# A change to a kernel

A Trainium2 kernel in Tile. Each change is traced through the code before it is run; then its result is given, and at the end why.

## The inputs

From the reference program:

~~~python
kernel_name = 'mk_adaln_d2_jaxref_r8_508d01'
~~~

The reference program's inputs, by name, type and shape:

~~~text
L0_attn_x: float32 [32, 256, 128]
L0_attn_Wq: float32 [128, 128]
L0_attn_bq: float32 [128]
L0_attn_Wk: float32 [128, 128]
L0_attn_bk: float32 [128]
L0_attn_Wv: float32 [128, 128]
L0_attn_bv: float32 [128]
L0_attn_Wo: float32 [128, 128]
L0_attn_bo: float32 [128]
L0_attn_slopes: float32 [16]
L0_ffn_router_weight: float32 [128, 16]
L0_ffn_gate_up_proj: float32 [16, 128, 128]
L0_ffn_gate_up_proj_bias: float32 [16, 128]
L0_ffn_down_proj: float32 [16, 64, 128]
L0_ffn_down_proj_bias: float32 [16, 128]
L0_c: float32 [32, 128]
L0_wmod: float32 [128, 768]
L1_attn_W_query: float32 [16, 128, 8]
L1_attn_W_key: float32 [16, 128, 8]
L1_attn_W_val: float32 [16, 128, 8]
L1_attn_W_out: float32 [16, 8, 128]
L1_ffn_router_w: float32 [16, 128]
L1_ffn_Wg: float32 [16, 128, 64]
L1_ffn_Wu: float32 [16, 128, 64]
L1_ffn_Wd: float32 [16, 64, 128]
L1_ffn_Sg: float32 [128, 256]
L1_ffn_Su: float32 [128, 256]
L1_ffn_Sd: float32 [256, 128]
L1_ffn_shared_gate_w: float32 [128, 1]
L1_c: float32 [32, 128]
L1_wmod: float32 [128, 768]
~~~

## The kernel

This version passes the check below. Parts that the changes do not touch are left out, as marked.

~~~python
import math
from contextlib import ExitStack
import concourse.bass as bass
import concourse.tile as tile
from concourse import mybir
from concourse.masks import make_identity
from concourse._compat import with_exitstack
F32 = mybir.dt.float32
U32 = mybir.dt.uint32
I32 = mybir.dt.int32
AF = mybir.ActivationFunctionType
ALU = mybir.AluOpType
AX = mybir.AxisListType
PSUM = bass.MemoryType.PSUM
B, S, D = 32, 256, 128
H, HD = 16, 8
E, FI, FS = 16, 64, 256
EPS = 1e-5
P = 128
CB = 2
CT = CB * S
NT = CT // P
NCHUNK = B // CB
NQ = S // P
G, J, R = 2, 8, 16
ST, A, W = 4, 2, 32
R_ROW, R_COL = HD, HD + 1
# ... lines 28 to 34 stand in the diff
        self.k = k
        self.first, self.end = GROUPS[k]
        self.l = self.first // NCHUNK
        self.tokens = (self.end - self.first) * CT
        self.stride = self.tokens + P
        self.rows = E * self.stride + P
        self.tiles = 2 * self.tokens // P + E
        self.batches = self.tiles // NT
HR = D + 1
H_W = D
TILES = 2 * 8 * CT // P + E
# ... lines 46 to 48 left out
def two_layers(
    ctx: ExitStack,
    tc: tile.TileContext,
    x: bass.AP,
    cT0: bass.AP,
    cT1: bass.AP,
    wmod0: bass.AP,
    wmod1: bass.AP,
    vecs: bass.AP,
    bv: bass.AP,
    sel: bass.AP,
    wq0: bass.AP,
    wk0: bass.AP,
    wv0: bass.AP,
    wo0: bass.AP,
    wr0: bass.AP,
    wg0: bass.AP,
    wu0: bass.AP,
    wd0: bass.AP,
    bd0: bass.AP,
    wq1: bass.AP,
    wk1: bass.AP,
    wv1: bass.AP,
    wo1: bass.AP,
    wr1: bass.AP,
    wg1: bass.AP,
    wu1: bass.AP,
    wd1: bass.AP,
    sg1: bass.AP,
    su1: bass.AP,
    sd1: bass.AP,
    out: bass.AP,
):
    nc = tc.nc
    scale = 1.0 / math.sqrt(HD)
    et = mybir.EngineType
    const = ctx.enter_context(tc.tile_pool(name="const", bufs=1))
    work = ctx.enter_context(tc.tile_pool(name="work", bufs=2))
    once = ctx.enter_context(tc.tile_pool(name="once", bufs=1))
    small = ctx.enter_context(tc.tile_pool(name="small", bufs=2))
    expp = ctx.enter_context(tc.tile_pool(name="expp", bufs=4))
    psc = ctx.enter_context(tc.tile_pool(name="psc", bufs=1, space=PSUM))
    ppv = ctx.enter_context(tc.tile_pool(name="ppv", bufs=1, space=PSUM))
    mm = ctx.enter_context(tc.tile_pool(name="pmm", bufs=1, space=PSUM))
    pe_ = ctx.enter_context(tc.tile_pool(name="pex", bufs=1, space=PSUM))
    dram = ctx.enter_context(tc.tile_pool(name="dram", bufs=1, space=bass.MemoryType.DRAM))
    groups = [Group(k) for k in range(len(GROUPS))]
    hs = [dram.tile([g.rows, HR], F32, tag=f"hs{g.k}", name=f"hs{g.k}") for g in groups]
    ys = [dram.tile([P * g.tiles, D], F32, tag=f"ys{g.k}", name=f"ys{g.k}") for g in groups]
    rows = [dram.tile([B, 7 * D], F32, tag=f"rows{l}", name=f"rows{l}") for l in range(2)]
    bgt = dram.tile([E, 2, FI], F32, tag="bgt", name="bgt")
    ctx.enter_context(
        tc.manual_schedule(engines={et.PE, et.Activation, et.DVE, et.Pool, et.SP})
    )
    early, behind_, late = {}, {}, {}
    def plan(at, where_, f, *args):
        where_.setdefault(at, []).append((f, args))
# ... lines 106 to 111 left out
    def loaded_at(step, name, src, shape):
        t = place_for(name, shape)
        plan(step, early, nc.sync.dma_start, t, src)
# ... lines 115 to 117 left out
    wms_ = once.tile([P, E, 2 * FI], F32, tag="wgu", name="wms").rearrange("p e n -> p (e n)")
# ... lines 119 to 127 left out
    xs.append(loaded("x1", x_rows(1), [P, NT, D]))
    for c in range(2, NCHUNK):
        xs.append(loaded_at(16 * (c - 2) - 7, f"x{c}", x_rows(c), [P, NT, D]))
    wo = [loaded_at(-9, "wo0", wo0, [P, D])]
    bvc = loaded_at(-9, "bvc", bv.rearrange("(p n) -> p n", n=1), [P, 1])
    plan(-8, early, nc.sync.dma_start, wms[0][:, 2 * D :], wmod0[:, 2 * D :])
    wr = [loaded_at(-5, "wr0", wr0, [P, E])]
    plan(-4, early, nc.sync.dma_start, cts[1], cT1)
    plan(-3, early, nc.sync.dma_start, wms[1], wmod1)
    wq.append(loaded_at(40, "wq1", wq1, [P, G * P]))
    wk.append(loaded_at(41, "wk1", wk1, [P, G * P]))
    wv.append(loaded_at(42, "wv1", wv1, [P, D]))
    wo.append(loaded_at(43, "wo1", wo1, [P, D]))
    wr1g = place_for("wr1g", [P, E + 1])
    plan(44, early, nc.sync.dma_start, wr1g[:, :E], wr1)
    wr.append(wr1g)
    sg = loaded_at(45, "sg1", sg1, [P, FS])
    su = loaded_at(46, "su1", su1, [P, FS])
    sd = loaded_at(47, "sd1", sd1, [P, 2, D])
    ident = const.tile([P, P], F32, tag="ident", name="ident")
    make_identity(nc, ident)
    mhalf = const.tile([P, NT], F32, tag="mhalf", name="mhalf")
    nc.gpsimd.memset(mhalf, -0.5)
    pos = once.tile([P, NT, FI], F32, tag="s", name="pos").rearrange("p q n -> p (q n)")
    nc.gpsimd.iota(pos, [[1, S]], base=0, channel_multiplier=0, allow_small_or_imprecise_dtypes=True)
    iota_e = const.tile([P, NT, E], F32, tag="iota_e", name="iota_e")
    vaug = [
        const.tile([P, NT, G * ST, A, W], F32, tag=f"vaug{i}", name=f"vaug{i}") for i in range(2)
    ]
    mpad = [const.tile([P, G, NQ, J, R], F32, tag=f"mpad{i}", name=f"mpad{i}") for i in range(2)]
    bqs = const.tile([P, G], F32, tag="bqs", name="bqs")
    masks = const.tile([P, A], F32, tag="masks", name="masks")
    kones = const.tile([P, A], F32, tag="kones", name="kones")
    chosen = const.tile([P, NCHUNK, NT, 2], F32, tag="chosen", name="chosen")
    rowed = const.tile([P, NCHUNK, 2, NT], F32, tag="rowed", name="rowed")
    kadd = const.tile([P, G, S], F32, tag="kadd", name="kadd")
    ones = const.tile([P, P], F32, tag="ones", name="ones")
    part = const.tile([P, 1], F32, tag="part", name="part")
    below = const.tile([P, P], F32, tag="below", name="below")
    ebase = {
        s_: const.tile([P, NT, E], F32, tag=f"ebase{s_}", name=f"ebase{s_}")
        for s_ in sorted({g.stride for g in groups})
    }
    empty = const.tile([P, HR], F32, tag="empty", name="empty")
    tile0 = const.tile([E, TILES], F32, tag="tile0", name="tile0")
    upto = const.tile([E, E], F32, tag="upto", name="upto")
    aT = const.tile([FI + 1, NT, P], F32, tag="aT", name="aT")
    def constants_1():
# ... lines 176 to 180 left out
        nc.vector.tensor_reduce(
            masks, ident.rearrange("p (j a r) -> p a j r", a=A, r=R), AX.XY, ALU.add
# ... lines 183 to 188 left out
    def constants_2():
        for i in range(2):
            nc.gpsimd.memset(vaug[i], 0.0)
            for a in range(A):
                nc.gpsimd.memset(vaug[i][:, :, :, a, a * R + HD : a * R + HD + 1], 1.0)
    def constants_3():
        nc.gpsimd.iota(part, [[0, 1]], base=0, channel_multiplier=1, allow_small_or_imprecise_dtypes=True)
        nc.gpsimd.memset(ones, 1.0)
        nc.gpsimd.iota(iota_e, [[0, NT], [1, E]], base=0, channel_multiplier=0, allow_small_or_imprecise_dtypes=True)
        nc.gpsimd.memset(empty, 0.0)
        nc.gpsimd.iota(tile0, [[P, TILES]], base=0, channel_multiplier=0, allow_small_or_imprecise_dtypes=True)
        nc.gpsimd.memset(aT[FI : FI + 1], 2.0)
        nc.vector.tensor_scalar(below, pos[:, :P], part, None, ALU.is_gt)
        for s_, t in ebase.items():
            nc.vector.tensor_scalar(t, iota_e, float(s_), None, ALU.mult)
        nc.vector.tensor_scalar(upto, pos[:E, :E], part[:E], None, ALU.is_ge)
        nc.vector.tensor_copy(wr1g[:, E : E + 1], vec[:, V_SG : V_SG + 1])
        for g in groups:
            nc.sync.dma_start(hs[g.k][E * g.stride :, :], empty)
    scattered = [[] for _ in groups]
    returned = [[] for _ in groups]
    def apart(ins, group, kept):
        tc.declare_no_dep(ins.ins, group=group, reason="rows of their own")
        tc.add_to_no_dep_group(group, ins.ins)
        kept.append(ins.ins)
    def behind(ins, kept):
        for k in kept:
            tc.add_manual_dep(
# ... lines 217 to 219 left out
                reason="reads rows of any of them",
            )
    def per_seq(t, i):
        return t[:, i * S : (i + 1) * S]
    def of_seq(t):
        return t.rearrange("p (i n) d -> p i n d", i=CB)
    def wide_row(r):
        return r.unsqueeze(2).to_broadcast([P, CB, NT // CB, D])
    def where(C):
        return divmod(C, NCHUNK)
    def group_of(C):
        return next((g for g in groups if g.first <= C < g.end), None)
    qas, kas, krs, q2s, exs, pvs, cus, ctxs = {}, {}, {}, {}, {}, {}, {}, {}
    xns, hTs, cxs, ps, routes, sts, zts = {}, {}, {}, {}, {}, {}, {}
    gbs, bcs, wogs, hrows, places, slots, yts, cnts = {}, {}, {}, {}, {}, {}, {}, {}
# ... lines 235 to 238 left out
    NU = CHUNKS * CB * G * 4
    AHEAD = 10
    other_homes = []
    def bank(n, name):
        return pe_.tile([P, CT], F32, tag=f"e{n}", name=name)
    def single(name):
        if other_homes:
            return bank(other_homes.pop(0), name)
        return mm.tile([P, CT], F32, tag="mm", name=name)
# ... lines 248 to 267 left out
    def mod_rows(l):
        def pe(p):
            nc.tensor.matmul(p[:B, : 4 * D], acts[l], wms[l][:, 2 * D : 6 * D], start=True, stop=True)
        def others(p):
            r = once.tile([P, NT, P], F32, tag="xT", name=f"r{l}")[:B]
            nc.vector.tensor_copy(r.rearrange("p k d -> p (k d)"), p[:B, : 4 * D])
            nc.vector.tensor_scalar(r[:, 2, :], r[:, 2, :], 1.0, None, ALU.add)
            t = work.tile([P, NT, D], F32, tag="yw", bufs=3, name=f"sgn{l}")[:B]
# ... lines 276 to 282 left out
            nc.sync.dma_start(rows[l][:, 2 * D : 6 * D], r.rearrange("p k d -> p (k d)"))
            if l == 0:
                nc.vector.tensor_tensor(t[:, 3, :], r[:, 0, :], bo_row[0], ALU.mult)
                nc.sync.dma_start(rows[l][:, 6 * D :], t[:, 3, :])
        return (f"rows{l}", pe, others)
    bo_row = []
    def bias_row():
        w = once.tile([P, NT, FI], F32, tag="a", name="wide")
        def before():
            nc.vector.tensor_copy(w[:, 0, :B], bvc.to_broadcast([P, B]))
            nc.vector.tensor_copy(w[:, 1, :B], vec[:, V_BO : V_BO + 1].to_broadcast([P, B]))
        def pe(p):
            nc.tensor.matmul(p[:B, :D], w[:, 0, :B], wo[0], start=True, stop=False)
            nc.tensor.matmul(p[:B, :D], w[:, 1, :B], ident, start=False, stop=True)
        def others(p):
            b_ = once.tile([P, NT, FI], F32, tag="g1", name="bop")[:B].rearrange("p q n -> p (q n)")
            nc.vector.tensor_copy(b_[:, :D], p[:B, :D])
            bo_row.append(b_[:, :D])
        return before, ("bop", pe, others)
    def expert_biases():
        def pe(p):
            nc.tensor.transpose(p[: 2 * NPAIR, :P], vec[:, V_BG : V_BG + 2 * NPAIR], ident)
        def others(p):
            b_ = once.tile([P, NT, FI], F32, tag="s", name="bts")[: 2 * NPAIR]
            b_ = b_.rearrange("p q n -> p (q n)")[:, :P]
            nc.scalar.copy(b_, p[: 2 * NPAIR, :P])
            for n in range(2):
                for a_ in range(2):
                    nc.sync.dma_start(
                        bgt.rearrange("(q a) n i -> a n q i", a=2)[a_, n],
                        b_[n * NPAIR : (n + 1) * NPAIR, a_ * FI : (a_ + 1) * FI],
                    )
        return ("bt", pe, others)
    def stats(C, ab, n):
        l, c = where(C)
        u = f"_{ab}{C}"
# ... lines 319 to 340 left out
    def norm(C, ab, n):
        l, c = where(C)
        u = f"_{ab}{C}"
        if n == 0:
            xns[C, ab] = once.tile([P, NT, D], F32, tag=f"xn{ab}", name=f"xn{u}")
# ... lines 346 to 354 left out
    def turned(xn, u):
        p = single(f"xnT{u}")
        for t in range(NT):
            nc.tensor.transpose(p[:, t * P : (t + 1) * P], xn(t), ident)
# ... lines 359 to 361 left out
    def mod_a(C):
        l, c = where(C)
        hTs[C] = once.tile([P, CT], F32, tag="hT", name=f"hT_a{C}")
# ... lines 365 to 373 left out
    def fetch_rows(C):
        l, c = where(C)
        bcs[C] = work.tile([P, CB, 3, D], F32, tag="bc", name=f"bc_{C}")
        nc.sync.dma_start(
            bcs[C].rearrange("p i k d -> p i (k d)"),
            rows[l][c * CB : (c + 1) * CB, 2 * D : 5 * D].partition_broadcast(P),
        )
        if l == 0:
            gbs[C] = once.tile([P, CB, D], F32, tag="gb", name=f"gb_{C}")
            nc.sync.dma_start(
                gbs[C], rows[l][c * CB : (c + 1) * CB, 6 * D :].partition_broadcast(P)
# ... lines 385 to 391 left out
    def gate_wo(C):
        l, c = where(C)
        wogs[C] = once.tile([P, CB, D], F32, tag="wog", name=f"wog_{C}")
        nc.gpsimd.tensor_tensor(
            wogs[C], wo[l].unsqueeze(1).to_broadcast([P, CB, D]), bcs[C][:, :, 0, :], ALU.mult
        )
    def h_rows(C):
        xn = xns[C, "b"]
        nc.gpsimd.tensor_tensor(of_seq(xn), of_seq(xn), wide_row(bcs[C][:, :, 2, :]), ALU.mult)
        hrows[C] = work.tile([P, NT, 2, HR], F32, tag="hrow", name=f"hrow_{C}")
# ... lines 402 to 407 left out
    def h_twice(C):
        if C == LAST:
            return
        nc.scalar.copy(hrows[C][:, :, 1, :D], hrows[C][:, :, 0, :D])
    def turn_b(C):
        ps["tb", C] = turned(lambda t: hrows[C][:, t, 0, :D], f"_b{C}")
    def keep_h(C):
        hTs[C, "b"] = (
            once.tile([P, CT], F32, tag="kr", name=f"hT_b{C}")
            if C == LAST - 1
            else work.tile([P, CT], F32, tag="hTb", name=f"hT_b{C}")
        )
        nc.scalar.copy(hTs[C, "b"], ps["tb", C])
    def logits(C):
# ... lines 422 to 427 left out
        routes[C] = router(lp, C)
    def route(C):
        if C != LAST:
            next(routes[C])
    everyone = []
    def router(lp, C):
# ... lines 434 to 457 left out
        else:
# ... lines 459 to 465 left out
            ex = small.tile([P, NT, E], F32, tag="exr", name=f"exr{u}")
# ... lines 467 to 470 left out
            zts[C] = small.tile([P, NT, 1], F32, tag="z", bufs=4, name=f"z{u}")
            nc.vector.tensor_scalar(zts[C], zt, 1.0, 0.25, ALU.add, ALU.mult)
            sm = small.tile([P, NT, 1], F32, tag="sm", name=f"sm{u}")
            nc.vector.tensor_reduce(sm[:, :, 0], ex, AX.X, ALU.add)
            nc.vector.reciprocal(sm, sm)
            nc.vector.tensor_tensor(val, ex, sm.to_broadcast([P, NT, E]), ALU.mult)
# ... lines 477 to 487 left out
        nc.vector.scalar_tensor_tensor(
            hrows[C][:, :, :, H_W], top[:, :, 0:2], 0.5, rs.to_broadcast([P, NT, 2]), ALU.mult, ALU.mult
        )
        oh = small.tile([P, 2, NT, E], F32, tag="oh", name=f"oh{u}")
        for n in range(2):
            nc.vector.tensor_tensor(
                oh[:, n], iota_e, ix[:, :, n : n + 1].to_broadcast([P, NT, E]), ALU.is_equal
# ... lines 495 to 497 left out
        if C == LAST:
            every = small.tile([P, NT, E], F32, tag="at", name=f"every{u}")
            for n, to in enumerate((every, both)):
                nc.vector.tensor_tensor(
                    to,
                    oh[:, n],
                    hrows[C][:, :, n, H_W : H_W + 1].to_broadcast([P, NT, E]),
# ... lines 505 to 507 left out
            everyone.append(every)
# ... lines 509 to 511 left out
        cnt = small.tile([P, NT + 1, E], F32, tag="cnt", bufs=3, name=f"cnt{u}")
# ... lines 513 to 521 left out
    def rank(C):
        if C == LAST:
# ... lines 524 to 529 left out
    def slot_1(C):
        if C == LAST:
            return
        at = small.tile([P, NT, E], F32, tag="at", name=f"at_{C}")
        nc.vector.tensor_tensor(at, ps["rk", C], ebase[group_of(C).stride], ALU.add)
        oh, _ = places[C]
        nc.gpsimd.tensor_tensor(oh, oh, at.unsqueeze(1).to_broadcast([P, 2, NT, E]), ALU.mult)
    def slot_2(C):
        if C == LAST:
            return
        oh, _ = places[C]
# ... lines 541 to 543 left out
        slots[C] = small.tile([P, 2, NT], U32, tag="slot", name=f"slot_{C}")
        nc.vector.tensor_copy(slots[C], sf)
    def scatter(C, n):
        if C == LAST:
# ... lines 548 to 550 left out
        ins = nc.gpsimd.indirect_dma_start(
            out=hs[g.k],
            out_offset=bass.IndirectOffsetOnAxis(ap=slots[C][:, k, t : t + 1], axis=0),
            in_=hrows[C][:, t, k, :],
            in_offset=None,
            bounds_check=g.rows - 1,
            oob_is_err=False,
        )
        apart(ins, f"scatter{g.k}", scattered[g.k])
    def gate_rows(C, tag="yg"):
        l, c = where(C)
        gr = once.tile([P, CB, D], F32, tag=tag, name=f"yg{C}")
        nc.sync.dma_start(
            gr, rows[l][c * CB : (c + 1) * CB, 5 * D : 6 * D].partition_broadcast(P)
# ... lines 565 to 570 left out
    def find_slots(C):
        l, c = where(C)
        oh = small.tile([P, 2, NT, E], F32, tag="oh2", bufs=1, name=f"oh2_{C}")
        for n in range(2):
            nc.vector.tensor_tensor(
                oh[:, n],
                iota_e,
                chosen[:, c, :, n : n + 1].to_broadcast([P, NT, E]),
                ALU.is_equal,
            )
        nc.vector.tensor_tensor(
            oh,
            oh,
            shifts[group_of(C).k].unsqueeze(1).unsqueeze(1).to_broadcast([P, 2, NT, E]),
# ... lines 585 to 590 left out
    def gather(C, n):
        g = group_of(C)
        k, t = divmod(n, NT)
        if n == 0:
            yts[C] = work.tile([P, NT, D], F32, tag="y", name=f"yt{C}")
        ins = nc.gpsimd.indirect_dma_start(
# ... lines 597 to 599 left out
            in_offset=bass.IndirectOffsetOnAxis(ap=gslots[C][:, k, t : t + 1], axis=0),
# ... lines 601 to 624 left out
    def proj_q(C, g):
        l, c = where(C)
        ps["q", C, g] = single(f"qp_{C}_{g}")
# ... lines 628 to 630 left out
    def keep_q(C, g):
        l, c = where(C)
        if g == 0:
            qas[C] = work.tile([P, G, CT], F32, tag="qa", name=f"qa_{C}")
        to, of = qas[C][:, g, :], ps["q", C, g]
# ... lines 636 to 639 left out
    def proj_k(C, g):
        l, c = where(C)
        ps["k", C, g] = single(f"kp_{C}_{g}")
# ... lines 643 to 645 left out
    def mask_k(C, g, of):
        for a in range(A):
# ... lines 648 to 654 left out
    def keep_k(C, g):
        l, c = where(C)
        if g == 0:
            kas[C] = work.tile([P, A, G, CT], F32, tag="ka", name=f"ka_{C}")
        of = ps["k", C, g]
# ... lines 660 to 662 left out
        krs[C, g] = once.tile([P, CT], F32, tag="kr", name=f"kr_{C}_{g}")
        nc.vector.tensor_tensor(
            krs[C, g].rearrange("p (i s) -> p i s", i=CB),
            of.rearrange("p (i s) -> p i s", i=CB),
            kadd[:, g : g + 1, :].to_broadcast([P, CB, S]),
# ... lines 668 to 680 left out
    def keep_v(C):
        for a in range(A):
            nc.scalar.copy(
                vaug[C % 2][:, :, :, a, a * R : a * R + HD],
                ps["v", C].rearrange("p t (g a d) -> p t g a d", a=A, d=HD)[:, :, :, a, :],
            )
    def copy_pv(C, i):
        cus[C, i] = once.tile([P, G, S], F32, tag="cu", name=f"cu_{C}_{i}")
        nc.scalar.copy(cus[C, i], pvs[C, i])
    def turn_pv(C, i):
        tp = mm.tile([P, NQ * G * J, R], F32, tag="mm", name=f"tp_{C}_{i}")
        for n in range(NQ):
            for g in range(G):
                m = (n * G + g) * J
                nc.tensor.transpose(
                    tp[:, m : m + J, :].rearrange("p j r -> p (j r)"),
                    cus[C, i][:, g, n * P : (n + 1) * P],
                    ident,
                )
        ps["tp", C, i] = tp
    def divide(C, i):
        tp = ps["tp", C, i]
        rec = small.tile([P, NQ * G * J, 1], F32, tag="rec", name=f"rec_{C}_{i}")
        nc.vector.reciprocal(rec, tp[:, :, HD : HD + 1])
        cx = once.tile([P, NQ * G * J, HD], F32, tag="cx", name=f"cx_{C}_{i}")
        nc.vector.tensor_tensor(cx, tp[:, :, 0:HD], rec.to_broadcast([P, NQ * G * J, HD]), ALU.mult)
        cxs[C, i] = cx
    def turn_ctx(C, i):
        ps["c", C, i] = single(f"cT_{C}_{i}")
        for n in range(NQ):
            nc.tensor.transpose(
                ps["c", C, i][:, n * P : (n + 1) * P],
                cxs[C, i][:, n * G * J : (n + 1) * G * J].rearrange("p g d -> p (g d)"),
                ident,
            )
    def keep_ctx(C, i):
        if i == 0:
            ctxs[C] = once.tile([P, CT], F32, tag="ctxT", name=f"ctxT_{C}")
        nc.scalar.copy(per_seq(ctxs[C], i), ps["c", C, i][:, :S])
# ... lines 720 to 732 left out
    def turn_max(C, i):
        pm = single(f"mT_{C}_{i}")
        for g in range(G):
            for n in range(NQ):
                nc.tensor.transpose(
                    pm[:, g * S + n * P : g * S + (n + 1) * P],
                    mpad[i][:, g, n].rearrange("p j r -> p (j r)"),
                    ident,
                )
        ps["m", C, i] = pm
    def shift_q(C, i):
        q2 = work.tile([P, G, S], F32, tag="q2", name=f"q2_{C}_{i}")
        nc.vector.tensor_tensor(
            q2,
            ps["m", C, i].rearrange("p (g s) -> p g s", g=G),
            qas[C][:, :, i * S : (i + 1) * S],
            ALU.add,
        )
        q2s[C, i] = q2
# ... lines 752 to 787 left out
    on_others_late = {
# ... lines 789 to 792 left out
        4: [(stats, 2, "a", 0), (scatter, -2, 0), (scatter, -2, 1)],
        5: [(stats, 2, "a", 1), (power, 2, "a"), (scatter, -2, 2)],
        6: [(offset, 2, "a"), (stats, -1, "b", 0), (scatter, -2, 3), (scatter, -2, 4)],
        7: [(stats, -1, "b", 1), (power, -1, "b"), (scatter, -2, 5)],
        8: [(offset, -1, "b"), (scatter, -2, 6), (scatter, -2, 7)],
# ... lines 798 to 804 left out
    def do(t, what, dc, *rest):
        C = t // 16 + dc
        if 0 <= C < CHUNKS:
            what(C, *rest)
    def pair(kind, name):
        return psc.tile([P, 2, NQ * S], F32, tag=f"sc{kind}", name=name)
    def maxima_parts(t, kind=1):
        C, i, s, a, half = unit(t)
        sc = pair(kind, f"s1_{t}")
        todo = []
        for n in range(NQ):
            for jj in range(2):
                r = slice((2 * half + jj) * W, (2 * half + jj + 1) * W)
                q0 = i * S + n * P
                todo.append(
                    (
                        sc[:, jj, n * S : (n + 1) * S],
                        qas[C][r, s, q0 : q0 + P],
                        kas[C][r, a, s, i * S : (i + 1) * S],
                    )
                )
        def after():
            to = mpad[i][:, s, :, 4 * half + a : 4 * half + a + 3 : 2, R_ROW]
            nc.vector.tensor_reduce(
                to.rearrange("p n j -> p j n"),
                sc.rearrange("p j (n s) -> p j n s", n=NQ),
# ... lines 831 to 835 left out
    def weigh_parts(t):
        C, i, s, a, half = unit(t)
        half = 1 - half
        sc = pair(0, f"s2_{t}")
        todo = []
        for n in range(NQ):
            for jj in range(2):
                r = slice((2 * half + jj) * W, (2 * half + jj + 1) * W)
                k0 = i * S + n * P
                todo.append(
                    (
                        sc[:, jj, n * S : (n + 1) * S],
# ... lines 848 to 851 left out
        def after():
            ex = expp.tile([P, 2, NQ * S], F32, tag="ex", name=f"ex_{t}")
            nc.scalar.activation(ex, sc, AF.Exp)
            exs[t] = ex
        return todo, after
    def values(t, n):
        C, i, s, a, _ = unit(t)
        if s == 0 and a == 0 and n == 0:
            pvs[C, i] = ppv.tile([P, G, S], F32, tag="pv", name=f"pv_{C}_{i}")
        for j in range(ST):
            ex = exs[t if j < 2 else t - 1]
            nc.tensor.matmul(
                pvs[C, i][j * W : (j + 1) * W, s, :],
                vaug[C % 2][:, i * NQ + n, s * ST + j, a, :],
                ex[:, j % 2, n * S : (n + 1) * S],
# ... lines 867 to 872 stand in the diff
            engines=[engine],
            min_val=0,
            max_val=top,
            skip_runtime_bounds_check_because="made on the chip from counts of tokens, within these bounds for any counts",
        )[1]
    weights = {}
    def fetch_weights(l):
        wgu = once.tile([P, E, 2 * FI], F32, tag="wgu", name=f"wgu{l}")
        wdd = once.tile([FI + 1, E, D], F32, tag="wdd", name=f"wdd{l}")
        for n, w in enumerate(((wg0, wu0), (wg1, wu1))[l]):
            nc.sync.dma_start(
                wgu[:, :, n * FI : (n + 1) * FI], w.rearrange("p (e i) -> p e i", e=E)
            )
        for n in range(2):
            nc.sync.dma_start(
                wdd[:FI].rearrange("i (q n) d -> i n q d", n=2)[:, n],
                (wd0, wd1)[l][n * FI : (n + 1) * FI].rearrange("i (q d) -> i q d", d=D),
            )
        if l == 0:
            nc.sync.dma_start(
                wdd[FI : FI + 1].rearrange("o e d -> o (e d)"), bd0.rearrange("(o e) d -> o (e d)", o=1)
            )
        weights[l] = wgu.rearrange("p e n -> p (e n)"), wdd.rearrange("p e d -> p (e d)")
    tables = {}
    def table_jobs(g):
        k = g.k
        tn = g.tiles
        begins = once.tile([1, E], I32, tag="begins", name=f"begins{k}")
        nn = once.tile([E, 1], F32, tag="nn", name=f"nn{k}")
        nt = once.tile([E, 1], F32, tag="nt", name=f"nt{k}")
        end = once.tile([E, 1], F32, tag="end", name=f"end{k}")
        rest = once.tile([E, 1], F32, tag="rest", name=f"rest{k}")
        used = once.tile([E, TILES], F32, tag="used", name=f"used{k}")
        shift = once.tile([E, 1], F32, tag="shift1", name=f"shift_{k}")
        wide_shift = once.tile([E, P], F32, tag="wshift", name=f"wshift{k}")
        row = once.tile([1, TILES], F32, tag="row", name=f"row{k}")
        table = small.tile([1, 2, TILES], I32, tag="table", name=f"table{k}")
        def count(p):
            last = cnts[g.end - 1][:, NT, :]
            nc.tensor.matmul(p[:E, 0:1], last, ones[:, 0:1], start=True, stop=True)
            nc.tensor.matmul(p[:1, P : P + E], ones[:, 0:1], last, start=True, stop=True)
        def counted(p):
            nc.vector.tensor_tensor(begins, p[:1, P : P + E], ebase[g.stride][:1, 0, :], ALU.add)
            nc.vector.tensor_copy(nn, p[:E, 0:1])
# ... lines 917 to 926 stand in the diff
        def added_up(p):
            nc.vector.tensor_copy(end, p[:E, 0:1])
            nc.vector.tensor_scalar(rest, nt, -1.0, float(g.stride), ALU.mult, ALU.add)
            nc.vector.tensor_scalar(used[:, :tn], tile0[:, :tn], end, None, ALU.is_ge)
            nc.vector.tensor_tensor(shift, end, nt, ALU.subtract)
            nc.vector.tensor_scalar(wide_shift, ones[:E, :], shift, None, ALU.mult)
        def look_up(p):
            nc.tensor.matmul(p[:1, 0:tn], ones[:E, 0:1], used[:, :tn], start=True, stop=True)
            nc.tensor.matmul(p[:1, tn : 2 * tn], rest, used[:, :tn], start=True, stop=True)
            nc.tensor.matmul(
                p[:, 2 * tn : 2 * tn + E], wide_shift, ident[:E, :E], start=True, stop=True
            )
        def looked_up(p):
            nc.vector.tensor_scalar(
                table[:, 0, :tn], p[:1, 0:tn], float(E - 1), float(P), ALU.min, ALU.mult
            )
            nc.vector.tensor_tensor(row[:, :tn], p[:1, tn : 2 * tn], tile0[:1, :tn], ALU.add)
            nc.vector.tensor_scalar(
                table[:, 1, :tn], row[:, :tn], float(E * g.stride), None, ALU.min
            )
            tables[k] = table
            shifts[k] = small.tile([P, E], F32, tag="shift", bufs=3, name=f"shift{k}")
# ... lines 949 to 954 stand in the diff
            (f"look{k}", look_up, looked_up),
        ]
# ... lines 957 to 967 stand in the diff
                behind(ins, scattered[k])
    def load_bias(g, b):
        k = g.k
        if g.l == 0:
            bgs[k, b] = once.tile([1, NT, 2 * FI], F32, tag="bg", name=f"bg{k}_{b}")
# ... lines 973 to 978 stand in the diff
        p = bank("a", f"t{k}_{b}").rearrange("p (q n) -> p q n", q=NT)
        for q in range(NT):
            nc.tensor.transpose(p[:, q, :], hl[k, b][:, q, :D], ident)
        pst[k, b] = p
    def keep_turned(g, b):
        k = g.k
        xTs[k, b] = once.tile([P, NT, P], F32, tag="xT", name=f"xT{k}_{b}")
# ... lines 986 to 992 stand in the diff
                p, ones[:1, :], bgs[k, b].rearrange("o q n -> o (q n)"), start=True, stop=False
            )
        for q in range(NT):
            nc.tensor.matmul(
                gus[k, b][:, q, :],
                xTs[k, b][:, q, :],
                weights[g.l][0][:, bass.ds(es[k, b][q], P)],
                start=(g.l == 1),
                stop=(g.l == 1 or q == NT - 1),
            )
    def act_1(g, b):
        k = g.k
        gate, upv = gus[k, b][:, :, :FI], gus[k, b][:, :, FI:]
        s = once.tile([P, NT, FI], F32, tag="s", name=f"s{k}_{b}")
        a_ = once.tile([P, NT, FI], F32, tag="a", name=f"a{k}_{b}")
        acs[k, b] = a_
        if g.l == 0:
            g1 = once.tile([P, NT, FI], F32, tag="g1", name=f"g1{k}_{b}")
            nc.vector.tensor_scalar(g1, gate, LIMIT, None, ALU.min)
            nc.vector.tensor_scalar(a_, upv, LIMIT, -LIMIT, ALU.min, ALU.max)
            mids[k, b] = s, g1
        else:
            nc.scalar.activation(s, gate, AF.Tanh, scale=0.5)
            nc.vector.scalar_tensor_tensor(a_, s, 1.0, gate, ALU.add, ALU.mult)
            nc.vector.tensor_tensor(a_, upv, a_, ALU.mult)
    def act_1b(g, b):
        if g.l == 0:
            s, g1 = mids[g.k, b]
            nc.scalar.activation(s, g1, AF.Tanh, scale=ALPHA / 2)
    def act_2(g, b):
        if g.l == 0:
            k = g.k
# ... lines 1025 to 1035 stand in the diff
    def keep_act(g, b):
        nc.scalar.copy(aT[:FI], pst["a", g.k, b][:FI])
# ... lines 1038 to 1044 stand in the diff
                aT[:kk, q, :],
                weights[g.l][1][:kk, bass.ds(es[k, b][q], P)],
                start=True,
                stop=True,
            )
    def weigh(g, b):
        k = g.k
        yws[k, b] = work.tile([P, NT, D], F32, tag="yw", bufs=3, name=f"yw{k}_{b}")
        nc.vector.tensor_tensor(
            yws[k, b], yps[k, b], hl[k, b][:, :, H_W : H_W + 1].to_broadcast([P, NT, D]), ALU.mult
        )
    def put(g, b):
        k = g.k
        ins = nc.sync.dma_start(
# ... lines 1059 to 1066 stand in the diff
        nc.sync.dma_start(t, wd1.rearrange("p (q d) -> p q d", d=D))
        sums.append(t)
    def dense_gates():
        sums.append(gate_rows(LAST, "gb"))
# ... lines 1071 to 1128 stand in the diff
        y = work.tile([P, NT, D], F32, tag="yw", bufs=3, name=f"dy{t}")[:, 0, :]
        nc.vector.tensor_tensor(y, sums[2][:, t, :], sums[1][:, t * CB // NT, :], ALU.mult)
        nc.vector.tensor_tensor(xs[c][:, t, :], y, xs[c][:, t, :], ALU.add)
        i, n = divmod(t, NT // CB)
        nc.sync.dma_start(out[c * CB + i, n * P : (n + 1) * P, :], xs[c][:, t, :])
    sas, sgr = {}, {}
    def shared_jobs(C):
        l, c = where(C)
        hT = hTs[C, "b"]
        def gate_job(n):
            def pe(p):
                nc.tensor.matmul(p, sg[:, n * P : (n + 1) * P], hT, start=True, stop=True)
            def others(p):
                sas[C, n] = a_ = work.tile([P, CT], F32, tag="sa", name=f"sa{C}_{n}")
                nc.scalar.activation(a_, p, AF.Tanh, scale=0.5)
                nc.vector.scalar_tensor_tensor(a_, a_, 1.0, p, ALU.add, ALU.mult)
            return (f"sg{C}_{n}", pe, others)
        def up_job(n):
            def pe(p):
                nc.tensor.matmul(p, su[:, n * P : (n + 1) * P], hT, start=True, stop=True)
            def others(p):
                nc.vector.tensor_tensor(sas[C, n], p, sas[C, n], ALU.mult)
                if n == 1:
                    sgr[C] = once.tile([P, CB, D], F32, tag="gb", name=f"sgr{C}")
                    nc.sync.dma_start(
                        sgr[C],
                        rows[l][c * CB : (c + 1) * CB, 5 * D : 6 * D].partition_broadcast(P),
                    )
            return (f"su{C}_{n}", pe, others)
        def down_pe(p):
            so = p.rearrange("p (t d) -> p t d", t=NT)
            for t in range(NT):
                for n in range(2):
                    nc.tensor.matmul(
                        so[:, t, :],
                        sas[C, n][:, t * P : (t + 1) * P],
                        sd[:, n, :],
# ... lines 1166 to 1168 left out
        def down_others(p):
            so = p.rearrange("p (t d) -> p t d", t=NT)
            o = work.tile([P, NT, D], F32, tag="sa", name=f"so_{C}")
# ... lines 1172 to 1177 left out
                    ALU.mult,
                    ALU.mult,
                )
            return lambda: nc.vector.tensor_tensor(xs[c], o, xs[c], ALU.add)
        return [gate_job(0), up_job(0), gate_job(1), up_job(1), (f"so{C}", down_pe, down_others)]
    done, starts = {}, {}
    free_from = 0
    for g in groups:
        base = max(16 * (g.end + 1) + (11 if g is not groups[-1] else 12), free_from)
# ... lines 1187 to 1215 stand in the diff
            assert done[g.k] < 16 * (g.first + NCHUNK - 3) + 13, (g.k, done[g.k])
    last_of_0 = max(done[g.k] for g in groups if g.l == 0)
    plan(20, early, fetch_weights, 0)
    plan(last_of_0 + 1, early, fetch_weights, 1)
    def store(C):
        nc.sync.dma_start(
            out[(C - NCHUNK) * CB : (C - NCHUNK + 1) * CB].rearrange("b (t p) f -> p (b t) f", p=P),
# ... lines 1223 to 1229 stand in the diff
        if g.l == 0:
            continue
        if at < done[g.k] + 2:
            at, left = done[g.k] + 2, 0
        for C in range(g.first, g.end):
            plan(at, behind_, find_slots, C)
            for n in range(8):
                while left == 0:
                    at += 1
                    left = ROOM[at % 16] if at < NU else (END_ROOM[at - NU] if at < NU + 12 else 3)
                left -= 1
                plan(at, behind_, gather, C, n)
            plan(at, behind_, y_gate, C)
            plan(at + 1, behind_, y_added, C)
# ... lines 1244 to 1265 stand in the diff
    first_bank = bank("a", "mod0")
    mod_columns(0, first_bank)
    for n in range(2):
        stats(0, "a", n)
    power(0, "a")
    offset(0, "a")
    keep_columns(0, first_bank)
    for n in range(2):
        norm(0, "a", n)
# ... lines 1275 to 1289 left out
    plan(-1, behind_, before_bias)
    plan(1, behind_, constants_3)
    plan(2, behind_, condition, 1)
# ... lines 1293 to 1305 left out
    for t in range(-AHEAD, END):
        place = t % 16
        m2, after2 = weigh_parts(t) if 0 <= t < NU else ([], None)
# ... lines 1309 to 1315 left out
        else:
            m1, after1 = maxima_parts(t + AHEAD) if t + AHEAD < NU else ([], None)
        for n in range(NQ):
# ... lines 1319 to 1324 left out
        for f, args in early.get(t, ()):
# ... lines 1326 to 1337 left out
        for stage in on_others_late.get(place, ()):
            if t < 0 and stage[0] is offset and t // 16 + stage[1] == 1:
                continue
            do(t, *stage)
        for f, args in behind_.get(t, ()):
            f(*args)
        if 2 <= t <= NU + 1:
            values(t // 2 * 2 - 1, t % 2)
        if place in on_pe and not (t < 0 and on_pe[place][0] is proj_v):
            do(t, *on_pe[place])
        for g in groups:
            if t == 16 * (g.end + 1) + 1:
                jobs[:0] = table_jobs(g)
        if place == 12 and NCHUNK <= t // 16 - 1 < LAST:
            jobs.extend(shared_jobs(t // 16 - 1))
        for f, args in late.get(t, ()):
            f(*args)
        if t >= 0 and jobs and (t >= NU or t % 3 == 0):
            for n in range(2 if t >= NU else 1):
# ... lines 1357 to 1363 stand in the diff
def _laid_out(d):
    import numpy as np
    f = {k: np.asarray(v) for k, v in d.items()}
    c = np.ascontiguousarray
    def heads(w):
        o = np.zeros((w.shape[0], G, J, R), np.float32)
        o[..., :HD] = w.reshape(w.shape[0], G, J, HD)
        return o.reshape(w.shape[0], G * P)
    def rows(v):
        return heads(v[None]).reshape(G, P).T
    def at(r, v):
# ... lines 1375 to 1377 left out
    def down(w):
        return c(w.reshape(NPAIR, 2 * FI, D).transpose(1, 0, 2)).reshape(P, NPAIR * D)
# ... lines 1380 to 1382 left out
    vec[:, V_BQ : V_BQ + G] = rows(f["L0_attn_bq"])
    vec[:, V_BK : V_BK + G] = rows(f["L0_attn_bk"])
    vec[:, V_SQ : V_SQ + G] = at(R_ROW, f["L0_attn_slopes"])
    vec[:, V_SK : V_SK + G] = at(R_COL, f["L0_attn_slopes"])
    vec[:, V_KONE] = at(R_ROW, np.float32(1))[:, 0]
    vec[:, V_QONE] = at(R_COL, np.float32(1))[:, 0]
# ... lines 1389 to 1393 left out
    sel = np.zeros((NPAIR, 2, FI, E), np.float32)
# ... lines 1395 to 1397 left out
    gu = f["L0_ffn_gate_up_proj"]
    return {
# ... lines 1400 to 1412 left out
        "wg0": wide(gu[:, :, ::2]),
        "wu0": wide(gu[:, :, 1::2]),
        "wd0": down(f["L0_ffn_down_proj"]),
# ... lines 1416 to 1423 left out
        "wd1": down(f["L1_ffn_Wd"]),
# ... lines 1425 to 1428 left out
def kernel(**inputs):
# ... lines 1430 to 1435 left out
    for name, a in _laid_out(inputs).items():
        arrays[f"in_{name}_dram"] = a
        args[name] = nc.dram_tensor(
            f"in_{name}_dram", a.shape, _mybir.dt.from_np(a.dtype), kind="ExternalInput"
        ).ap()
    args["out"] = nc.dram_tensor("out_0_dram", (B, S, D), F32, kind="ExternalOutput").ap()
# ... lines 1442 to 1445 left out
~~~

## The check

Each version is built for the chip and then run in the instruction-level simulator with its race detector on. The run must end, and the outputs must be finite and agree with the reference within bounds. A version can fail by a data race, a semaphore race, a deadlock, NaN or inf, wrong values, a read of memory that it has not written, or a refusal by the build. The simulator fills memory that was never written with NaN and refuses most reads of bytes that still belong to an earlier tile. Tile gives a tile its slot at its first write; tiles of one tag take their slots in the order in which the code first writes them, while other ready work may be reordered; a deadlock over slots is found when the kernel is built.

## Change 1, to the kernel above

~~~diff
--- before.py
+++ after.py
@@ -28,7 +28,7 @@
 NPAIR = E // 2
 ALPHA, LIMIT = 1.702, 7.0
 CHUNKS = 2 * NCHUNK
-GROUPS = ((0, 8), (8, 16), (16, 23), (23, 28), (28, 31))
+GROUPS = ((0, 8), (8, 16), (16, 24), (24, 29), (29, 31))
 LAST = CHUNKS - 1
 class Group:
     def __init__(self, k):
@@ -867,6 +867,7 @@
                 start=(a == 0 and n == 0),
                 stop=(a == 1 and n == NQ - 1),
             )
+    begins_at = {}
     def held(t, engine, top):
         return nc.values_load_multi_w_load_instructions(
             t,
@@ -917,10 +918,13 @@
             nc.vector.tensor_scalar(used[:, :tn], tile0[:, :tn], nn, None, ALU.is_lt)
             nc.vector.tensor_reduce(nt, used[:, :tn], AX.X, ALU.add)
             nc.vector.tensor_scalar(nt, nt, float(P), None, ALU.mult)
-            for n in range(E):
-                for v in held(begins[:, n : n + 1], et.SP, g.rows - P):
+            if g is not groups[-1]:
+                fill(0, E, et.SP, nc.sync)
+        def fill(n0, n1, engine, queue):
+            for n in range(n0, n1):
+                for v in held(begins[:, n : n + 1], engine, g.rows - P):
                     apart(
-                        nc.sync.dma_start(hs[k][bass.ds(v, P), :], empty), f"scatter{k}", scattered[k]
+                        queue.dma_start(hs[k][bass.ds(v, P), :], empty), f"scatter{k}", scattered[k]
                     )
         def add_up(p):
             nc.tensor.matmul(p[:E, 0:1], upto, nt, start=True, stop=True)
@@ -949,6 +953,9 @@
             nc.vector.tensor_tensor(
                 shifts[k], p[:, 2 * tn : 2 * tn + E], ebase[g.stride][:, 0, :], ALU.subtract
             )
+        if g is groups[-1]:
+            for n in range(E // 2):
+                plan(16 * (g.end + 1) + 3 + n, early, fill, 2 * n, 2 * n + 2, et.Activation, nc.scalar)
         return [
             (f"count{k}", count, counted),
             (f"add{k}", add_up, added_up),
@@ -957,11 +964,7 @@
     hl, es, bgs, xTs, gus, acs, yps, yws, pst, mids = {}, {}, {}, {}, {}, {}, {}, {}, {}, {}
     def load(g, b):
         k = g.k
-        if g is groups[-1] and b % 9 < 4:
-            t = expp.tile([P, 2, NQ * S], F32, tag="ex", name=f"hl{k}_{b}")
-            hl[k, b] = t.rearrange("p j n -> p (j n)")[:, : NT * HR].rearrange("p (q n) -> p q n", q=NT)
-        else:
-            hl[k, b] = work.tile([P, NT, HR], F32, tag="hl", bufs=5, name=f"hl{k}_{b}")
+        hl[k, b] = home(g, b)
         for q, v in enumerate(held(tables[k][:, 1, b * NT : (b + 1) * NT], et.SP, g.rows - P)):
             ins = nc.sync.dma_start(hl[k, b][:, q, :], hs[k][bass.ds(v, P), :])
             if b == 0 and q == 0:
@@ -973,6 +976,30 @@
             flat = bgt.rearrange("e n i -> (e n i)").rearrange("(o f) -> o f", o=1)
             for q, v in enumerate(held(tables[k][:, 0, b * NT : (b + 1) * NT], et.SP, (E - 1) * P)):
                 nc.sync.dma_start(bgs[k, b][:, q, :], flat[:, bass.ds(v, P)])
+    end_banks, homes = [], {}
+    def bank_of(g, b, usual, n, name):
+        if begins_at[g.k, b] < NU:
+            return bank(usual, name)
+        if n == 2:
+            return bank("b", name)
+        if not end_banks:
+            end_banks.append(pair(0, "end_banks"))
+        return end_banks[0][:, n, :]
+    def home(g, b):
+        m = sum(1 for k in begins_at if k < (g.k, b) and begins_at[k] >= NU)
+        if begins_at[g.k, b] < NU or m >= 10:
+            return work.tile([P, NT, HR], F32, tag="hl", bufs=5, name=f"hl{g.k}_{b}")
+        if 3 <= m < 7:
+            t = expp.tile([P, 2, NQ * S], F32, tag="ex", name=f"hl{g.k}_{b}").rearrange("p j n -> p (j n)")
+            n = 0
+        else:
+            n = m % 3 if m < 3 else m - 7
+            if n == 0:
+                homes[0] = work.tile([P, A, G, CT], F32, tag="ka", name=f"hl{g.k}_{b}").rearrange(
+                    "p a g n -> p (a g n)"
+                )
+            t = homes[0]
+        return t[:, n * NT * HR : (n + 1) * NT * HR].rearrange("p (q n) -> p q n", q=NT)
     def turn(g, b):
         k = g.k
         es[k, b] = held(tables[k][:, 0, b * NT : (b + 1) * NT], et.PE, (E - 1) * P)
@@ -986,7 +1013,7 @@
         nc.scalar.copy(xTs[k, b], pst[k, b])
     def up(g, b):
         k = g.k
-        p = bank("b" if g is groups[-1] else "a", f"gu{k}_{b}")
+        p = bank_of(g, b, "a", 2, f"gu{k}_{b}")
         gus[k, b] = p.rearrange("p (q n) -> p q n", q=NT)
         if g.l == 0:
             nc.tensor.matmul(
@@ -1025,11 +1052,9 @@
             s, g1 = mids[k, b]
             nc.vector.scalar_tensor_tensor(g1, s, 1.0, g1, ALU.add, ALU.mult)
             nc.vector.scalar_tensor_tensor(acs[k, b], acs[k, b], 1.0, g1, ALU.add, ALU.mult)
-    def other_bank(g, n, name):
-        return pair(n, name)[:, 0, :] if g is groups[-1] else bank("b", name)
     def turn_act(g, b):
         k = g.k
-        p = other_bank(g, 0, f"aT{k}_{b}").rearrange("p (q n) -> p q n", q=NT)
+        p = bank_of(g, b, "b", 0, f"aT{k}_{b}").rearrange("p (q n) -> p q n", q=NT)
         for q in range(NT):
             nc.tensor.transpose(p[:FI, q, :], acs[k, b][:, q, :], ident)
         pst["a", k, b] = p
@@ -1038,7 +1063,7 @@
     def down(g, b):
         k = g.k
         kk = FI + 1 - g.l
-        yps[k, b] = other_bank(g, 1, f"y{k}_{b}").rearrange("p (q n) -> p q n", q=NT)
+        yps[k, b] = bank_of(g, b, "b", 1, f"y{k}_{b}").rearrange("p (q n) -> p q n", q=NT)
         for q in range(NT):
             nc.tensor.matmul(
                 yps[k, b][:, q, :],
@@ -1059,8 +1084,9 @@
             ys[k][b * CT : (b + 1) * CT, :].rearrange("(q p) d -> p q d", p=P), yws[k, b]
         )
         returned[k].append(ins.ins)
-    sums, dn_ps, dn_as, dn_aT, dn_pt = [], {}, {}, {}, {}
-    UNITS = [(t, part) for t in range(NT) for part in (0, 1, 2)]
+    sums, dn_ps, dn_as, dn_aT = [], {}, {}, {}
+    UNITS = [(t, part) for t in range(NT) for part in range(5)]
+    dn_banks = []
     def pairs_weights():
         t = work.tile([P, G, CT], F32, tag="qa", name="wpairs")
         t = t.rearrange("p g (q d) -> p (g q) d", d=D)
@@ -1071,58 +1097,52 @@
         sums.append(ppv.tile([P, G, S], F32, tag="pv", name="ysum").rearrange("p g (t d) -> p (g t) d", d=D))
     def dense_up(n):
         t, part = UNITS[n]
-        dn_ps[n] = p = pair(n % 2, f"du{n}")
+        if not dn_banks:
+            dn_banks.append(pair(1, "dn_banks"))
+        dn_ps[n] = p = dn_banks[0][:, n % 2, :]
         hT = hTs[LAST, "b"][:, t * P : (t + 1) * P]
-        if part < 2:
-            for q in range(2):
-                at = (2 * part + q) * CT
-                nc.tensor.matmul(
-                    p[:, q, :], hT, weights[1][0][:, at : at + CT], start=True, stop=True
-                )
+        if part < 4:
+            w = weights[1][0][:, part * CT : (part + 1) * CT]
+            nc.tensor.matmul(p, hT, w, start=True, stop=True)
         else:
             for q, w in enumerate((sg, su)):
-                nc.tensor.matmul(p[:, 0, q * FS : (q + 1) * FS], hT, w, start=True, stop=True)
+                nc.tensor.matmul(p[:, q * FS : (q + 1) * FS], hT, w, start=True, stop=True)
     def dense_act(n):
         t, part = UNITS[n]
         p = dn_ps[n]
-        s = once.tile([P, G, S], F32, tag="cu", name=f"ds{n}").rearrange("p g s -> p (g s)")
-        a_ = work.tile([P, G, S], F32, tag="q2", name=f"da{n}").rearrange("p g s -> p (g s)")
+        s = once.tile([P, G, S], F32, tag="cu", name=f"ds{n}").rearrange("p g s -> p (g s)")[:, :FS]
+        a_ = work.tile([P, G, S], F32, tag="q2", name=f"da{n}").rearrange("p g s -> p (g s)")[:, :FS]
         dn_as[n] = a_
-        if part < 2:
-            gu = p.rearrange("p k (e n i) -> p (k e) n i", n=2, i=FI)
+        if part < 4:
+            gu = p.rearrange("p (e n i) -> p e n i", n=2, i=FI)
             gate, upv = gu[:, :, 0, :], gu[:, :, 1, :]
             s, a_ = (v.rearrange("p (e i) -> p e i", i=FI) for v in (s, a_))
-            w = everyone[0][:, t, 8 * part : 8 * part + 8].unsqueeze(2).to_broadcast([P, 8, FI])
+            w = everyone[0][:, t, 4 * part : 4 * part + 4].unsqueeze(2).to_broadcast([P, 4, FI])
         else:
-            gate, upv = p[:, 0, :FS], p[:, 0, FS:]
-            s, a_ = s[:, :FS], a_[:, :FS]
+            gate, upv = p[:, :FS], p[:, FS:]
             w = zts[LAST][:, t, :].to_broadcast([P, FS])
         nc.scalar.activation(s, gate, AF.Tanh, scale=0.5)
         nc.vector.scalar_tensor_tensor(a_, s, 1.0, gate, ALU.add, ALU.mult)
         nc.vector.tensor_tensor(a_, upv, a_, ALU.mult)
         nc.vector.tensor_tensor(a_, a_, w, ALU.mult)
     def dense_turn(n):
-        m = 4 if UNITS[n][1] < 2 else 2
-        dn_pt[n] = single(f"dt{n}")
-        for q in range(m):
+        for q in range(2):
             nc.tensor.transpose(
-                dn_pt[n][:, q * P : (q + 1) * P], dn_as[n][:, q * P : (q + 1) * P], ident
+                dn_ps[n][:, q * P : (q + 1) * P], dn_as[n][:, q * P : (q + 1) * P], ident
             )
     def dense_keep(n):
-        m = 4 if UNITS[n][1] < 2 else 2
         dn_aT[n] = once.tile([P, CT], F32, tag=("ctxT", "hT")[n % 2], name=f"dT{n}")
-        nc.scalar.copy(dn_aT[n][:, : m * P], dn_pt[n][:, : m * P])
+        nc.scalar.copy(dn_aT[n][:, : 2 * P], dn_ps[n][:, : 2 * P])
     def dense_down(n):
         t, part = UNITS[n]
-        w = sums[0][:, 4 * part : 4 * part + 4, :] if part < 2 else sd
-        m = 4 if part < 2 else 2
-        for q in range(m):
+        w = sums[0][:, 2 * part : 2 * part + 2, :] if part < 4 else sd
+        for q in range(2):
             nc.tensor.matmul(
                 sums[2][:, t, :],
                 dn_aT[n][:, q * P : (q + 1) * P],
                 w[:, q, :],
                 start=(part == 0 and q == 0),
-                stop=(part == 2 and q == m - 1),
+                stop=(part == 4 and q == 1),
             )
     def dense_add(t):
         l, c = where(LAST)
@@ -1187,29 +1207,25 @@
         if g is not groups[-1]:
             base += (1 - base) % 3
         starts[g.k] = base
-        pace, back, end_ = (1, 2, 4) if g is groups[-1] else (3, 4, 6)
+        s0 = base - 3
+        products = {}
         for b in range(g.batches):
-            s0 = base + pace * b
-            plan(s0 - ((3 if pace == 1 else 5) if b else 2), early, load, g, b)
+            s0 = base if b == 0 else s0 + 1 if s0 >= NU else s0 + 3
+            begins_at[g.k, b] = s0
+            quick = s0 >= NU
+            back, end_ = (2, 4) if quick else (4, 6)
+            plan(s0 - ((3 if quick else 5) if b else 2), early, load, g, b)
             plan(s0 - 1, early, load_bias, g, b)
-            plan(s0 + back + 1, early, keep_act, g, b)
-            plan(s0 + 2, early, act_1, g, b)
-            plan(s0 + 1, early, keep_turned, g, b)
             plan(s0 + 2, behind_, act_1b, g, b)
-            plan(s0 + back, early, act_2, g, b)
-            plan(s0 + end_, early, weigh, g, b)
             plan(s0 + end_, behind_, put, g, b)
-        for b in range(g.batches + 3):
-            for f, behind_turn in ((turn, 0), (up, 1), (down, back + 1), (turn_act, back)):
-                at = base + pace * b
-                n = b
-                if pace == 1:
-                    n, at = b - behind_turn, base + b
-                else:
-                    at += behind_turn
-                if 0 <= n < g.batches:
-                    plan(at, late, f, g, n)
-        s0 = base + pace * (g.batches - 1)
+            for f, at in ((turn, 0), (up, 1), (down, back + 1), (turn_act, back)):
+                products.setdefault(s0 + at, {})[f] = b
+            for f, at in ((weigh, end_), (keep_act, back + 1), (act_2, back), (act_1, 2), (keep_turned, 1)):
+                plan(s0 + at, early, f, g, b)
+        for at, what in products.items():
+            for f in (turn, up, down, turn_act) if at >= NU else (turn_act, down, turn, up):
+                if f in what:
+                    plan(at, late, f, g, what[f])
         free_from = s0 + 3
         done[g.k] = s0 + end_
         if g.l == 0:
@@ -1223,7 +1239,7 @@
             xs[C - NCHUNK],
         )
     ROOM = (2, 2, 2, 2, 1, 1, 1, 1, 1, 1, 0, 2, 2, 2, 2, 2)
-    END_ROOM = (2, 2, 2, 1, 0, 0, 0, 0, 0, 1, 0, 2)
+    END_ROOM = (2, 2, 1, 1, 0, 0, 0, 0, 0, 1, 0, 2)
     END = 0
     at, left = 16 * (CHUNKS - 3) + 4, 0
     for g in groups:
@@ -1244,22 +1260,22 @@
             plan(at + 2, early, store, C)
             END = max(END, at + 3)
     plan(16 * LAST + 2, early, pairs_weights)
-    R0, D0 = 16 * (LAST + 1) + 13, done[groups[-1].k]
+    R0, D0 = 16 * (LAST + 1) + 13, 16 * (LAST + 1) + 14
     plan(D0 - 1, behind_, dense_gates)
     for n in range(len(UNITS) + 2):
-        if n >= 2:
-            plan(D0 + n, late, dense_down, n - 2)
-            if UNITS[n - 2][1] == 2:
-                plan(D0 + n + 1, early, dense_add, UNITS[n - 2][0])
         if n < len(UNITS):
             plan(D0 + n, late, dense_up, n)
             plan(D0 + n + 1, early, dense_act, n)
+        if n >= 2:
+            plan(D0 + n, late, dense_down, n - 2)
+            if UNITS[n - 2][1] == 4:
+                plan(D0 + n + 1, early, dense_add, UNITS[n - 2][0])
         if 1 <= n <= len(UNITS):
             plan(D0 + n, late, dense_turn, n - 1)
             plan(D0 + n + 1, early, dense_keep, n - 1)
     END = max(END, D0 + len(UNITS) + 4)
-    for at, where_ in enumerate((early, behind_, early, behind_, early, early)):
-        plan(R0 + at // 2, where_, lambda: next(routes[LAST]))
+    for at, where_ in ((0, early), (0, behind_), (1, early), (1, early), (1, behind_), (1, behind_)):
+        plan(R0 + at, where_, lambda: next(routes[LAST]))
     jobs = []
     after_job = []
     condition(0)
@@ -1357,7 +1373,13 @@
                 if n == 1 and not (jobs and name[:2] == "sg" and jobs[0][0][:2] == "su"):
                     break
                 name, pe, others = jobs.pop(0)
-                p = pair((t + n) % 2, name)[:, 0, :] if t >= NU else bank("a", name)
+                if t < NU:
+                    p = bank("a", name)
+                else:
+                    assert t < R0, (t, name)
+                    if not dn_banks:
+                        dn_banks.append(pair(1, "dn_banks"))
+                    p = dn_banks[0][:, n, :]
                 pe(p)
                 after_job.append((others, p))
     assert not jobs and not after_job
~~~

### Trace

1. Hunks in order.
- `GROUPS`: layer-1 groups become (16,24), (24,29), (29,31); sizes of `hs`, `ys`, `ebase`.
- `begins_at`: new dict.
- `counted`/`fill`: the padding DMAs into `hs[k]` become a function; the last group skips them in `counted`.
- `plan(... fill ...)`: the last group's fills go to the Activation queue, steps 515 to 522.
- `load`, `home`: `hl` comes from tags `hl`, `ex`, `ka`.
- `bank_of`, `up`, `turn_act`, `down`: late batches use `eb` and one tile `end_banks` (tag `sc0`).
- Dense path: 20 units, one tile `dn_banks` (tag `sc1`), transposes in place.
- Pacing loop, `END_ROOM`, `D0`, router steps, late jobs into `dn_banks`.

2. Sizes. NT=4, NCHUNK=16, LAST=31, NU=32·2·2·4=512. Group 2: 4096 tokens, tiles 64+16=80 = `TILES`, 20 batches. Group 3: 2560 tokens, 56 tiles, 14 batches. Group 4: 1024 tokens, 32 tiles, 8 batches. `look_up` for tn=80 uses 176 columns, as groups 0 and 1 do. Strides 4224, 2688, 1152: three `ebase` tiles against four before, so SBUF shrinks.

3. Start steps. Group 0: 155→157, last s0 214, done 220, under 221. Group 1: 283, last 340, done 346, under 16·21+13=349. Group 2: 16·25+11=411→412, last 469, `free_from` 472. Group 3: 491→493; s0 = 493, 496, 499, 502, 505, 508, 511, then 514 (511<512 adds 3), 515 … 520; done 524, `free_from` 523. Group 4: base max(524,523)=524, s0 524…531, done 535. R0=525, D0=526.

4. Bank `ea` at the change of pace. Batch 6 of group 3: `turn` 511 late, `keep_turned` 512 early, `up` 512 late in `ea`, `act_1` 513 early. `turn` of batch 7 takes `ea` at 514 late, after those readers. Quick batches: `turn` at s0, read s0+1 early, next `turn` s0+1 late. Each slot is released by earlier-issued work.

5. Bank `eb`. Batch 6 is slow: `turn_act` 515 late, `keep_act` 516 early, `down` 516 late, `weigh` 517 early, all `eb`. Batch 7 `up` also takes `eb` at 515 late; batch 8 `up` at 516 late. At 515 (≥NU) the order is `turn, up, down, turn_act`: `up(3,7)` writes `gu3_7` in `eb`, then `turn_act(3,6)` asks for `eb` (`bank_of(g, b, "b", 0, …)` with begins 511<NU returns `bank("b")`). `pe_` has bufs=1. Does the release of `gu3_7` wait on something behind `turn_act(3,6)`? Its readers are `act_1(3,7)`, s0+2=516 early, issued after.

6. `act_1(3,7)`, layer 1: `s = once.tile(tag="s")`, `a_ = once.tile(tag="a")`, bufs=1. ScalarE writes `s` reading `gate`; VectorE `scalar_tensor_tensor(a_, s, 1.0, gate, …)` first-writes `a3_7`, and `tensor_tensor(a_, upv, a_)` reads `upv`. Both VectorE instructions read `gu3_7`. The slot of tag `a` is held by `a3_6`, written at 513 and read by `turn_act(3,6)`: `transpose(p[:FI, q, :], acs[k, b][:, q, :], ident)`. The cycle:
- `turn_act(3,6)` needs slot `eb`, held by `gu3_7`.
- `gu3_7` is released only after the VectorE reads in `act_1(3,7)`.
- those instructions write `a3_7`, needing slot `a`, held by `a3_6`.
- `a3_6` is released only after `turn_act(3,6)`.
Reordering cannot break it, since tiles of tag `eb` are first written in code order: `gu3_7` before `aT3_6`. A second block: at 516 early, batch 6 entries come first, so `keep_act(3,6)` stands on ScalarE ahead of the Tanh of `act_1(3,7)` and waits on the same transposes.

7. Recheck of the numbers behind step 5. `s0 = base if b == 0 else s0 + 1 if s0 >= NU else s0 + 3` parses as base, else (+1 if ≥NU else +3). base 491: (1−491)%3 = (−490)%3 = 2, giving 493; `free_from` 472 is lower. 493+18=511 for b=6, `quick` false, back=4: `turn_act` at 515. b=7: 514, `up` at 515. `products[515]` holds turn→8, up→7, turn_act→6, and down→none (batch 5: 508+5=513). `plan` appends, and `late.get(t)` runs in list order. NU: `unit(t)` has C, i, s, a, half; 16 steps a chunk by `t // 16`, 32·16=512, agreeing with CB·G·4=16. With the slow order `(turn_act, down, turn, up)` the cycle would not arise, but `at >= NU` selects the other at 515. The collision stands.

8. Step 516 late adds `up(3,8)` then `down(3,6)` in `eb`, and `turn_act(3,7)` into `end_banks`. `gu3_8` is read by `act_1(3,8)` at 517 early, listed after `weigh(3,6)`, which reads the `down` result on VectorE: a further block in issue order under `manual_schedule`. It comes after the first.

9. `home`. Quick batches count m=0…5+ : group 3 batches 7–13 are m 0–6, group 4 m 7–14. `ka` tile: A·G·CT=2048 floats, three homes of 516 = 1548 fit. `ex`: 1024 ≥ 516, four homes on bufs=4. m=7 takes the second `ka` slot; m≥10 returns to `hl`. Load of m=0 at 511 needs a `ka` slot: chunk 30's is done, chunk 31's stays live. Fits.

10. `fill` for group 4. `table_jobs` runs at 513 and plans 515…522, all in the future. `begins` must be written by `counted` before 515: `count4` is popped at 513; the lines that run `after_job` are left out. `nc.scalar.dma_start` is an HWDGE queue, legal. First load at 522 early was planned before the fill of 522 (planned at run time, appended), so `behind(ins, scattered[k])` omits the last two fills, experts 14 and 15, and later loads carry no edge. Tile's own tracking of `hs[k]` with dynamic offsets decides this; a possible race, reachable only if the build succeeds.

11. Dense path. `part<4`: 512 columns = 4 experts × 128; `everyone` slice of 4; `a_` 256 wide; two transposes into the bank after `dense_act` has read it; `sums[0]` pairs 2·part, 2·part+1 match. `dense_up(n+2)` reuses the bank at D0+n+2 late, after `dense_keep(n)` at D0+n+2 early. `start` at part 0 clears the bank bits, after the previous t group ended. `everyone` must exist by 527: router steps end at 526 behind; router lines are left out.

12. Weighing. The slot cycle of steps 5–6 between tags `eb` and `a` follows from printed lines, holds on every schedule, and is met at build. The `fill` race of step 10 is only possible and comes later. The forecast is a deadlock over slots found when the kernel is built.

Verdict before the run: it deadlocks (chance of passing: 4 in 100).

### Result

The version deadlocked.

~~~text
DeadlockException: Deadlock detected!
Tile aT3_6_22084 (needed by I-22085, InstMatmult from kernel.py::1059) is waiting for a slot of tag 'eb' of pool 'pex' (bufs=1); all of that tag's slots are held by gu3_7_22079.
If the tiles on a line above must be live at the same time, raise bufs= for their tag or give some of them another tag.
  line 1464, in kernel: with _tile.TileContext(nc) as tc:
~~~

## Trying a fix

Steps 5 to 7 found it: `aT3_6` waits for the only `eb` slot, held by `gu3_7`, whose readers stand behind `aT3_6`. The pacing line set it off. A repair must start quick batches after batch 6's last `eb` use, `weigh` at 517, also curing step 8.

~~~diff
--- before.py
+++ after.py
@@ -1211,5 +1211,5 @@
         products = {}
         for b in range(g.batches):
-            s0 = base if b == 0 else s0 + 1 if s0 >= NU else s0 + 3
+            s0 = base if b == 0 else s0 + 1 if s0 >= NU else s0 + 5 if s0 + 3 >= NU else s0 + 3
             begins_at[g.k, b] = s0
             quick = s0 >= NU
~~~

Batch 7 now starts at 516, so `gu3_7` enters `eb` at 517 late, after `weigh` of batch 6. Group 3 is done at 526; group 4 starts at 525 and ends at 536. Its first loads move to 523, behind all fills, which removes step 10's risk. Later gathers and the dense path meet group 4 one or two steps shifted; left-out lines may still hide a slot conflict or race there. Chance of passing: 66 in 100.

The patched version passed the check.

The run confirms that the build gets past the slot wait and that every check holds in the simulator; the patched version was not run on a chip. It does not show which edge closed the cycle, nor test the fill race of step 10 separately. The patch cures the fault and keeps the quick pace. It gives up part of the overlap: batch 7 starts two steps later and group 4 one. Only group 3 crosses `NU` between batches, so no other place needs it. The try was too strict in saying that quick batches must start after `weigh` at 517: batch 7 starts at 516, and it is its `up` in `eb`, at 517 late, that comes after that `weigh`. Step 7 had also named another way out of the first wait, the slow order of the products at 515.

## Why change 1 failed

The message's advice, more slots or separate tags, is for tiles that must be live at once. `gu3_7` and `aT3_6` need not be: with one slot, the readers of the tile written first must be able to run before the next tile of the tag is written. Nothing in `bank_of` separates them at the change of pace: it chooses by the step at which a batch begins, while a slow batch goes on using its bank after `NU`.

Before the change a whole group kept one pace. Only the last group's `up` used `eb` for that purpose, from 525 on, after group 3's final `weigh` at 520.

On a chip. The build stops while the instructions are being ordered, so no program exists and nothing reaches a chip.

The trace in hindsight. The forecast was right. Steps 5 and 6 decided it, naming the two tiles and the tag of the message; step 7's recount of 493, 511, 514 and 515 holds.

The message confirms the wait on `eb` but not whether tag `a` or the ScalarE order closes the cycle. Step 10 rested on left-out `after_job` lines and on unknown tracking of `hs[k]`; step 11 on left-out router lines. The `fill` race of step 10 was not reached in the failing version, and the patched version moves that load to 523, so the doubt stays open. The block of step 8 was not run either.

To carry over. When a software pipeline changes pace and buffer assignment in the middle of a group, list step by step the stages of the last slow batches and the first quick batches for each tag whose slots they share. Check that each holder's readers do not wait on work that needs the same tag later in code order.
